# A change to a kernel

A Trainium2 kernel in raw Bass. Each change is traced through the code before it is run; then its result is given, and at the end why.

## The inputs

The reference program's inputs, by name, type and shape:

~~~text
L0_attn_X: float32 [1, 1024, 256]
L0_attn_ln_w: float32 [256]
L0_attn_ln_b: float32 [256]
L0_attn_W_in: float32 [256, 768]
L0_attn_W_out: float32 [256, 256]
L0_ffn_Wg: float32 [8, 256, 256]
L0_ffn_Wu: float32 [8, 256, 256]
L0_ffn_Wd: float32 [8, 256, 256]
L0_ffn_Ga: float32 [2, 256, 64]
L0_ffn_Gb: float32 [2, 64, 256]
L0_ffn_Ua: float32 [2, 256, 64]
L0_ffn_Ub: float32 [2, 64, 256]
L0_ffn_Da: float32 [2, 256, 64]
L0_ffn_Db: float32 [2, 64, 256]
L0_ffn_Wr: float32 [256, 8]
L0_ffn_temperature: float32 [1]
L1_attn_Wq: float32 [256, 2048]
L1_attn_Wk: float32 [256, 2048]
L1_attn_Wv: float32 [256, 2048]
L1_attn_Wb: float32 [256, 16]
L1_attn_bb: float32 [16]
L1_attn_Wg: float32 [256, 2048]
L1_attn_Wo: float32 [2048, 256]
L1_attn_qconv_w: float32 [2048, 4]
L1_attn_qconv_b: float32 [2048]
L1_attn_kconv_w: float32 [2048, 4]
L1_attn_kconv_b: float32 [2048]
L1_attn_qn_w: float32 [128]
L1_attn_qn_b: float32 [128]
L1_attn_kn_w: float32 [128]
L1_attn_kn_b: float32 [128]
L1_ffn_gate_weight: float32 [16, 256]
L1_ffn_gate_up_weights: float32 [16, 352, 256]
L1_ffn_down_weights: float32 [16, 256, 176]
L1_ffn_shared_gate_up: float32 [704, 256]
L1_ffn_shared_down: float32 [256, 352]
~~~

## The kernel

This version passes the check below. Parts that the changes do not touch are left out, as marked.

~~~python
import math
from contextlib import ExitStack
import numpy as np
import concourse.bass as bass
import concourse.mybir as mybir
F32 = mybir.dt.float32
F32R = mybir.dt.float32r
BF16 = mybir.dt.bfloat16
ALU = mybir.AluOpType
ACT = mybir.ActivationFunctionType
AX = mybir.AxisListType.X
P = 128
# ... lines 13 to 15 left out
DK = D // P
HALF = 512
EPS = 1e-5
class Scope:
# ... lines 20 to 26 left out
    def sb(self, name, shape, dt=F32):
        return self.ctx.enter_context(self.nc.sbuf_tensor(f"{self.tag}_{name}", shape, dt))
    def ps(self, name, shape, dt=F32):
        return self.ctx.enter_context(self.nc.psum_tensor(f"{self.tag}_{name}", shape, dt))
# ... lines 31 to 45 left out
FE = 256
# ... lines 47 to 53 left out
MROWS = 2
SLOTS = 8
VW = 32
CW = DH + 1
GROUP = 4
NGROUP = NH // GROUP
SIDE = GROUP * DH
BLOCK_ROWS = ((0, 2 * DH), (2 * DH, DH))
SIDE_ROWS = P // 2
QUARTER = T // 4
class GoldenFirst:
    def __init__(self, ring, w_out, w_out_loaded, raw_loaded, parts, sums, later, a_loaded):
        self.both_sums, self.later, self.a_loaded = sums, later, a_loaded
        self.sums = [sums[:, n * HALF:(n + 1) * HALF] for n in range(2)]
        flat = later[:, :, :].rearrange("p a t -> p (a t)")
        self.a = flat[:, 0:3 * FK * P].rearrange("p (m k t) -> p m k t", m=3, k=FK)
        self.b = flat[:, 3 * FK * P:6 * FK * P].rearrange("p (m f) -> p m f", m=3)
        self.ring, self.w_out, self.w_out_loaded, self.raw_loaded = ring, w_out, w_out_loaded, raw_loaded
        self.high = [parts[0][:, b, :].rearrange("p (m k f) -> p m k f", m=2, k=DK) for b in range(2)]
        self.ctx_parts = [parts[1][:, n, :] for n in range(2)]
def attention_block(nc, x, xn, context, ident, neg_half, xT, tables, parts, w_v, sources, golden, golden_sources):
    x_tiles, ln_w, ln_b, w_in, rope_table = sources
    w_v, w_out_high = w_v
    temps = [golden.ring[b][0][:, :, :, :].rearrange("p m k f -> p m (k f)") for b in range(2)]
    load_w_out, load_low_rank, load_ring = golden_sources
    with Scope(nc, "attn") as s:
        ln_rows, inner_wb = s.sb("ln_rows", [2 * DK, P]), s.sb("inner_wb", [P, 2, DK])
        rope = s.sb("rope", [P, NT, 2, ROT // 2])
        half_scale = s.sb("half_scale", [P, 1])
        w_qk, w_swap = s.sb("w_qk", [P, DK, NGROUP, 2 * SIDE]), s.sb("w_swap", [P, DK, 2 * SIDE])
        stats, mean_var = s.sb("stats", [P, NT, 6]), s.sb("mean_var", [P, NT, 2])
        var, rstd, shift = s.sb("var", [P, NT, 2]), s.sb("rstd", [P, NT, 2]), s.sb("shift", [P, NT])
        v = s.sb("v", [P, NT, NH, VW])
        q_stack, k_stack = s.sb("q_stack", [P, SLOTS, HALF], F32R), s.sb("k_stack", [P, SLOTS, T], F32R)
        minus_ones = s.sb("minus_ones", [MROWS, T], F32R)
        row_max = [s.sb(f"row_max{b}", [P, NT]) for b in range(2)]
        max_tok = s.sb("max_tok", [P, 2, MROWS, NT // 2], F32R)
        max_rows = s.sb("max_rows", [MROWS * NT, P], F32R)
        probs = s.sb("probs", [P, PB, T])
        later = golden.later
        ctx_T = [s.sb(f"ctx_T{b}", [P, QUARTER]) for b in range(2)]
        whole, inv = s.sb("whole", [P, 2, 2, 4, CW]), s.sb("inv", [P, 2, 2, 4])
        ps_pair1, ps_pair2 = s.ps("rows_q1", [P, T]), s.ps("rows_k01", [P, T])
        ps_tile = [golden.both_sums, ps_pair1, ps_pair2]
        ps_q = [b[:, n * HALF:(n + 1) * HALF] for b in ps_tile[0:2] for n in range(2)]
        ps_k = [ps_pair2[:, n * HALF:(n + 1) * HALF] for n in range(2)] + [s.ps("rows_k2", [P, HALF])[:, :]]
        ps_ctx = s.ps("ctx", [P, HALF])
        sums = ps_ctx[:, 0:QUARTER]
        inner = probs[:, 0:2, :].rearrange("p a (c d) -> p (a c) d", d=D)
        rope_rows = [probs[:, 2 + n, :].rearrange("p (c d) -> p c d", c=NT) for n in range(2)]
        turned = [b[:, :].rearrange("p (k t) -> p k t", k=DK) for b in (ps_ctx, ps_q[3], ps_ctx, ps_q[3])]
        ps_table = [[ps_q[0], ps_q[1]], [ps_q[2], ps_k[0]]]
        ps_first = [[ps_k[1], ps_k[2]], [ps_k[0], ps_q[2]]]
        ps_ln = ps_k[1][:, 0:2 * DK]
        ps_v = [ps_q[0], ps_q[1], ps_k[1], ps_k[2]]
        sem = s.sem
        const_zeroed, const_ready = sem("const_zeroed"), sem("const_ready")
        x_loaded = [sem(f"x_loaded{j}") for j in range(4)]
        rope_loaded, ln_loaded, first_loaded, rest_loaded, v_loaded = (
            sem(n) for n in ("rope_loaded", "ln_loaded", "first_loaded", "rest_loaded", "v_loaded"))
        ln_turned, ln_copied = sem("ln_turned"), sem("ln_copied")
        var_ready, rstd_ready, inner_ready, x_turned, xT_ready = (
            sem(n) for n in ("var_ready", "rstd_ready", "inner_ready", "x_turned", "xT_ready"))
        shift_ready, rope_ready, table_turned, table_ready = (
            sem(n) for n in ("shift_ready", "rope_ready", "table_turned", "table_ready"))
        w_swapped, projected, v_projected, v_ones, v_copied = (
            sem(n) for n in ("w_swapped", "projected", "v_projected", "v_ones", "v_copied"))
        rotated, high_done, low_done = (sem(n) for n in ("rotated", "high_done", "low_done"))
        pieced, piece_copied, prepared = (sem(n) for n in ("pieced", "piece_copied", "prepared"))
        swapped = [sem(f"swapped{half}") for half in range(2)]
        stacked = [sem(f"stacked{b}") for b in range(SLOTS)]
        scored_q, maxed = sem("scored_q"), sem("maxed")
        ones_ready, ones_stacked = sem("ones_ready"), sem("ones_stacked")
        max_split, max_turned, max_copied, max_stacked = (
            sem(n) for n in ("max_split", "max_turned", "max_copied", "max_stacked"))
        scored_k, exped = sem("scored_k"), sem("exped")
        summed, ctx_copied = sem("summed"), sem("ctx_copied")
        early_turned, early_high, early_split, ring_high, w_out_split = (
            sem(n) for n in ("early_turned", "early_high", "early_split", "ring_high", "w_out_split"))
        ctx_turned, ctx_taken, inverted, normed = (sem(n) for n in ("ctx_turned", "ctx_taken", "inverted", "normed"))
# ... lines 134 to 140 stand in the diff
        SWAPPED_AFTER = {1: 2, 2: 3, 6: 4, 7: 5}
        PREPARED_AFTER = {0: 0, 1: 1, 2: 2, 3: 3, 7: 4, 8: 5}
        FIRST_STACKED, FIRST_MAX_IN = 3, 3
        NORM_AT = {1: range(4, 6), 2: range(6, 8)}
        W_OUT_AFTER, LOW_RANK_AFTER, RING_AFTER = 10, 13, 14
        EARLY_AT = {Q_ROUNDS: (("turn", 0),), Q_ROUNDS + 1: (("rows", 0), ("rows", 1)),
                    Q_ROUNDS + 2: (("project", 0), ("project", 1)), Q_ROUNDS + 3: (("turn", 1),)}
        def rounds():
            for q in range(ROUNDS_ALL):
                k, w = q - K_LAG, q - W_LAG
                yield (q, q if q < Q_ROUNDS else None, k if 0 <= k < Q_ROUNDS else None, w if 0 <= w < Q_ROUNDS else None)
        def head_at(q, lag):
            h, r = divmod(q - lag, ROUNDS)
            return h if r == 0 and 0 <= h < NH else None
        def tile_bank(n):
            return n % 3 if n < 2 * PIECES else n % 2
        tile_before = {n: max((m for m in range(n) if tile_bank(m) == tile_bank(n)), default=None) for n in range(2 * Q_ROUNDS)}
        K_SIDES = ((0, 1), (1, 1), (0, 0), (1, 0))
# ... lines 159 to 170 stand in the diff
        ring_first = ring.index(("exped", 1))
# ... lines 172 to 179 stand in the diff
            if n in (ring_first, ring_first + 1):
                return None
            return ring[ring_first - 1] if n == ring_first + 2 else ring[before] if before >= 0 else None
        def plain_half(n):
            return temps[n][:, 0, :] if n < 2 else later[:, n - 2, :]
        def stack_block(eng, h, m, block):
            first, n = BLOCK_ROWS[block]
            at = m * SIDE + h % GROUP * DH
            src = parts[h // GROUP % 2][at:at + DH, :, :].bitcast(F32)
            for side in range(2):
                rows = slice(side * SIDE_ROWS + first, side * SIDE_ROWS + first + n)
                cols = slice(side * HALF, (side + 1) * HALF)
                if m == 0 and block == 0:
                    out, part = q_stack[rows, h % SLOTS, :], src[:, 0:1, cols].to_broadcast((DH, 2, HALF))
                elif m == 0:
                    out, part = q_stack[rows, h % SLOTS, :], src[:, 1, cols]
                elif block == 0:
                    out, part = k_stack[rows, h % SLOTS, :], src[:, :, :]
                else:
                    out, part = k_stack[rows, h % SLOTS, :], src[:, 0, :]
                eng.dma_start(out.bitcast(F32), part).then_inc(stacked[h % SLOTS], 16)
        def stack_first_q(eng, side, block):
            first, n = BLOCK_ROWS[block]
            rows = slice(side * SIDE_ROWS + first, side * SIDE_ROWS + first + n)
            src = parts[0][0:DH, block, side * HALF:(side + 1) * HALF].bitcast(F32)
            if block == 0:
                src = src.rearrange("p (o t) -> p o t", o=1).to_broadcast((DH, 2, HALF))
            eng.dma_start(q_stack[rows, 0, :].bitcast(F32), src).then_inc(stacked[0], 16)
        def stack_first_k(eng, half, side, block):
            first, n = BLOCK_ROWS[block]
            rows = slice(side * SIDE_ROWS + first, side * SIDE_ROWS + first + n)
            cols = slice(half * HALF, (half + 1) * HALF)
            src = parts[0][SIDE:SIDE + DH, :, cols] if block == 0 else parts[0][SIDE:SIDE + DH, 0, cols]
            eng.dma_start(k_stack[rows, 0, cols].bitcast(F32), src.bitcast(F32)).then_inc(stacked[0], 16)
        def swap_rows(eng, n):
            for e in range(2):
                eng.dma_start(temps[n % 2][e:P:2, 1, :], plain_half(n)[1 - e:P:2, :]).then_inc(swapped[n % 2], 16)
        def all_stacked(h):
            return 16 * (4 * len(BLOCK_ROWS) * (h // SLOTS + 1) + (4 if h % SLOTS == 0 else 0))
        with nc.Block() as block:
            @block.sync
            def _(sp):
                def stack_head(h):
                    if h >= SLOTS:
                        sp.wait_ge(scored_k, 2 * NT * (h - SLOTS + 1))
                    for n in range(len(BLOCK_ROWS)):
                        for m in range(2):
                            stack_block(sp, h, m, n)
                def swap(n):
                    sp.wait_ge(piece_copied, n + 1)
                    sp.wait_ge(prepared, n - 1)
                    swap_rows(sp, n)
                def load_x(j):
                    sp.dma_start(x[:, 2 * j:2 * j + 2, :], x_tiles[:, 2 * j:2 * j + 2, :]).then_inc(x_loaded[j], 16)
                load_x(0)
                load_x(1)
                load_x(2)
                load_x(3)
                for m in range(2):
                    sp.dma_start(w_qk[:, :, 0, m * SIDE:(m + 1) * SIDE], w_in[:, :, m * D:m * D + SIDE]).then_inc(first_loaded, 16)
                sp.dma_start(w_v[:, :, :], w_in[:, :, 2 * D:3 * D]).then_inc(v_loaded, 16)
                for m in range(2):
                    for k in range(DK):
                        sp.dma_start(w_qk[:, k, 1:NGROUP, m * SIDE:(m + 1) * SIDE],
                                     w_in[:, k, m * D + SIDE:(m + 1) * D].rearrange("p (g d) -> p g d", d=SIDE))\
                            .then_inc(rest_loaded, 16)
                sp.wait_ge(low_done, 1)
                for side in range(2):
                    stack_first_k(sp, 0, side, 0)
                stack_first_q(sp, 0, 1)
                sp.wait_ge(high_done, 2)
                stack_first_q(sp, 1, 0)
                sp.wait_ge(low_done, 2)
                stack_first_k(sp, 1, 0, 0)
                stack_first_q(sp, 1, 1)
                stack_head(1)
                stack_head(2)
                for h in range(NH):
                    sp.wait_ge(max_copied, h + 1)
                    for side in range(2):
# ... lines 260 to 353 left out
                                   base=0, pattern=[[-1, P]], channel_multiplier=1).then_inc(const_ready, 1)
                rope_tables()
                power(0)
                power(1)
                swap_weights()
                power(2)
                power(3)
                pool.drain()
                for h in range(NH):
                    split_maxima(h)
                    if h in PREPARED_AFTER:
                        prepare(PREPARED_AFTER[h])
                    if h >= 3:
                        weigh_ctx(h - 3)
                    if h == NH - 2:
                        split_w_out()
                for h in (NH - 3, NH - 2, NH - 1):
                    weigh_ctx(h)
            @block.tensor
            def _(pe):
                def turn_table(n, half):
                    if n == 0 and half == 0:
                        pe.wait_ge(const_ready, 1)
                        pe.wait_ge(rope_ready, 1)
                    for c in range(4):
                        i = pe.transpose(ps_table[n][half][:, c * P:(c + 1) * P], rope_rows[n][:, 4 * half + c, :], ident[:, :])
                    i.then_inc(table_turned, 1)
                def turn_ln():
                    pe.wait_ge(ln_loaded, 32)
                    pe.transpose(ps_ln, ln_rows[:, :], ident[0:2 * DK, 0:2 * DK]).then_inc(ln_turned, 1)
                def turn_inner(j):
                    pe.wait_ge(inner_ready, j + 1)
                    if j >= 2:
                        pe.wait_ge(xT_ready, j - 1)
                    for c in range(2):
                        for k in range(DK):
                            i = pe.transpose(turned[j][:, k, c * P:(c + 1) * P], inner[:, 2 * j + c, k * P:(k + 1) * P],
                                             ident[:, :])
                    i.then_inc(x_turned, 1)
                def project(out, w, cols):
                    for k in range(DK):
                        i = pe.matmul(out, w[:, k, :], xT[:, k, cols], start=(k == 0),
                                      stop=(k == DK - 1))
                    return i
                def project_first(half, m):
                    pe.wait_ge(xT_ready, 2 * half + 2)
                    if half == 0 and m == 0:
                        pe.wait_ge(first_loaded, 32)
                    if half == 0 and m == 1:
                        pe.wait_ge(w_swapped, DK)
                    if half == 1 and m == 0:
                        pe.wait_ge(table_ready, 4)
                    project(ps_first[half][m][:, :], (w_qk[:, :, 0, :], w_swap)[m], slice(half * HALF, (half + 1) * HALF))\
                        .then_inc(projected, 1)
                def project_values(n):
                    pe.wait_ge(v_loaded, 16)
                    if n >= 2:
                        pe.wait_ge(rotated, 1)
                    for c in range(2):
                        for k in range(DK):
                            i = pe.matmul(ps_v[n][:, c * D:(c + 1) * D], xT[:, k, (2 * n + c) * P:(2 * n + c + 1) * P],
                                          w_v[:, k, :], start=(k == 0), stop=(k == DK - 1))
                    i.then_inc(v_projected, 1)
                def ring_free(job):
                    before = ring_before(job)
                    if before is not None:
                        done = {"exped": exped, "ctx_taken": ctx_taken, "piece_copied": piece_copied, "max_copied": max_copied}
                        pe.wait_ge(done[before[0]], before[1])
                    return ring_bank(job)
                def project_piece(n):
                    if n == 0:
                        pe.wait_ge(rest_loaded, 64)
                        pe.wait_ge(v_copied, 4)
                    out = ring_free(("piece_copied", n + 1))
                    for k in range(DK):
                        i = pe.matmul(out, w_qk[:, k, 1 + n // 2, :], xT[:, k, n % 2 * HALF:(n % 2 + 1) * HALF], start=(k == 0),
                                      stop=(k == DK - 1))
                        if n == FIRST_MAX_IN and k == 0:
                            turn_max(0)
                    i.then_inc(pieced, 1)
# ... lines 434 to 446 stand in the diff
                def score_rows_q(q, side, half):
                    h, r = divmod(q, ROUNDS)
                    n = 2 * q + side
                    if r == 0 and side == 0 and half == 0:
                        pe.wait_ge(stacked[h % SLOTS], all_stacked(h))
                    if half == 0 and n == 0:
                        pe.wait_ge(v_copied, 2)
                    if half == 0 and n == 2:
                        pe.wait_ge(v_copied, 3)
                    if half == 0 and tile_before[n] is not None:
                        pe.wait_ge(maxed, tile_before[n] + 1)
                    rows = slice(side * SIDE_ROWS, side * SIDE_ROWS + QROWS)
                    pe.matmul(ps_tile[tile_bank(n)][:, half * HALF:(half + 1) * HALF],
                              q_stack[rows, h % SLOTS, r * P:(r + 1) * P],
                              k_stack[rows, h % SLOTS, half * HALF:(half + 1) * HALF], start=True, stop=True)\
                        .then_inc(scored_q, 1)
                def score_rows_k(k, n):
                    h, r = divmod(k, ROUNDS)
                    odd, side = K_SIDES[n]
                    if r == 0 and n == 0:
                        pe.wait_ge(max_stacked, 16 * 2 * (h + 1))
                        if h == 0:
                            pe.wait_ge(ones_stacked, 16 * 2)
                            pe.wait_ge(maxed, 2 * PIECES)
                    out = ring_free(("exped", 4 * k + n + 1))
                    rows = slice(side * SIDE_ROWS, side * SIDE_ROWS + QROWS + MROWS)
                    t = 2 * r + odd
                    pe.matmul(out, k_stack[rows, h % SLOTS, t * P:(t + 1) * P], q_stack[rows, h % SLOTS, :],
                              start=True, stop=True).then_inc(scored_k, 1)
                def weigh(w, odd):
                    h, r = divmod(w, ROUNDS)
                    t = 2 * r + odd
                    pe.wait_ge(exped, 4 * w + 3 + odd)
                    if t == 0 and h >= 1:
                        pe.wait_ge(ctx_copied, h)
                    for j in range(4):
                        i = pe.matmul(sums[j * VW:(j + 1) * VW, :], v[:, t, h, :],
                                      probs[:, (2 * w + odd) % PB, j * QUARTER:(j + 1) * QUARTER],
                                      start=(t == 0), stop=(t == NT - 1))
                    i.then_inc(summed, 1)
                def turn_early(half):
                    if half == 0:
                        pe.wait_ge(maxed, 2 * Q_ROUNDS)
                        pe.wait_ge(normed, NH // 2)
                    else:
                        pe.wait_ge(early_split, 1)
                    for c in range(4):
                        i = pe.transpose(ps_q[2][:, c * P:(c + 1) * P], context[:, 4 * half + c, 0:P], ident[:, :])
                    i.then_inc(early_turned, 1)
                def add_rows(j):
                    for c in range(2):
                        pe.matmul(ps_q[j][:, c * D:(c + 1) * D], ident[:, :], xn[:, 2 * j + c, :], start=(c == 0), stop=False)
                def project_early(j):
                    if j == 0:
                        pe.wait_ge(early_split, 1)
                        pe.wait_ge(w_out_split, 1)
                    for c in range(2):
                        rows = slice((2 * j + c) * P, (2 * j + c + 1) * P)
                        matmul3(pe, ps_q[j][:, c * D:(c + 1) * D], [q[:, rows] for q in golden.ctx_parts],
                                [q[:, 0, :] for q in (w_out_high, golden.w_out[1])], False, False)
                turn_table(0, 0)
                turn_table(0, 1)
                turn_ln()
                turn_inner(0)
                turn_table(1, 0)
                turn_inner(1)
                turn_table(1, 1)
                project_first(0, 0)
                turn_inner(2)
                turn_inner(3)
                project_first(0, 1)
                project_first(1, 0)
                project_first(1, 1)
                for n in range(3):
                    project_values(n)
                for n, q, k, w in rounds():
                    if k is None and q is not None:
                        for half in range(2):
                            for side in range(2):
                                score_rows_q(q, side, half)
                    if k is not None:
                        for p in range(2):
                            if q is not None:
                                score_rows_q(q, 0, p)
# ... lines 531 to 538 stand in the diff
                                score_rows_q(q, 1, p)
                            score_rows_k(k, 2 + p)
                    if w is not None:
                        weigh(w, 1)
                    if n == 0:
# ... lines 544 to 549 stand in the diff
                        {"turn": turn_early, "rows": add_rows, "project": project_early}[what](j)
            @block.scalar
            def _(act):
                def copy_table(n, half):
                    act.wait_ge(table_turned, 2 * n + half + 1)
                    act.activation(tables[:, n, half * HALF:(half + 1) * HALF], ps_table[n][half][:, :], ACT.Copy,
                                   scale=half_scale[:, 0:1]).then_inc(table_ready, 1)
                def copy_ln():
                    act.wait_ge(ln_turned, 1)
                    act.activation(inner_wb[:, :, :].rearrange("p n k -> p (n k)"), ps_ln, ACT.Copy).then_inc(ln_copied, 1)
                def copy_xT(j):
                    act.wait_ge(x_turned, j + 1)
                    if j == 0:
                        act.wait_ge(ln_copied, 1)
                    for k in range(DK):
                        i = act.activation(xT[:, k, 2 * j * P:(2 * j + 2) * P], turned[j][:, k, :], ACT.Identity,
                                           scale=inner_wb[:, 0, k:k + 1], bias=inner_wb[:, 1, k:k + 1])
                    i.then_inc(xT_ready, 1)
                def high(half):
                    cols = slice(half * HALF, (half + 1) * HALF)
                    act.wait_ge(rotated, half + 1)
                    act.activation(parts[0][:, 0, cols], temps[half][:, 0, :], ACT.Copy).then_inc(high_done, 1)
                def copy_values(n):
                    act.wait_ge(v_projected, n + 1)
                    if n == 0:
                        act.wait_ge(v_ones, 1)
                    for c in range(2):
                        i = act.activation(v[:, 2 * n + c, :, 0:DH],
                                           ps_v[n][:, c * D:(c + 1) * D].rearrange("p (h d) -> p h d", h=NH), ACT.Copy)
                    i.then_inc(v_copied, 1)
                def norm_x(c):
                    if c == 0:
                        act.wait_ge(shift_ready, 1)
                    act.activation(xn[:, c, :], x[:, c, :], ACT.Identity, scale=rstd[:, c, 0:1], bias=shift[:, c:c + 1])
                def copy_piece(n):
                    act.wait_ge(pieced, n + 1)
                    if n < 2:
                        act.wait_ge(low_done, n + 1)
# ... lines 588 to 593 stand in the diff
                    act.wait_ge(summed, NT * (h + 1))
                    if h >= 2:
                        act.wait_ge(ctx_turned, h - 1)
                    act.activation(ctx_T[h % 2][:, :], sums, ACT.Copy).then_inc(ctx_copied, 1)
                def take_ctx(h):
# ... lines 599 to 605 stand in the diff
                    if n < 2 and 2 * k + odd >= PB:
                        act.wait_ge(summed, 2 * k + odd - PB + 1)
                    act.wait_ge(scored_k, 4 * k + n + 1)
                    act.activation(probs[:, (2 * k + odd) % PB, side * HALF:(side + 1) * HALF],
                                   ring_bank(("exped", 4 * k + n + 1)), ACT.Exp).then_inc(exped, 1)
                def stack_ones():
                    act.wait_ge(ones_ready, 1)
                    for side in range(2):
                        at = side * SIDE_ROWS + QROWS
                        ones = minus_ones[:, :].bitcast(F32).rearrange("p (o t) -> p o t", o=1).to_broadcast((MROWS, SLOTS, T))
                        act.dma_start(k_stack[at:at + MROWS, :, :].bitcast(F32), ones).then_inc(ones_stacked, 16)
                act.dma_start(rope[:, :, :, :], rope_table).then_inc(rope_loaded, 16)
                for n, rows in enumerate((ln_w, ln_b)):
                    act.dma_start(ln_rows[n * DK:(n + 1) * DK, :], rows).then_inc(ln_loaded, 16)
                copy_ln()
                copy_table(0, 0)
                copy_xT(0)
                copy_table(0, 1)
                copy_xT(1)
                copy_table(1, 0)
                copy_table(1, 1)
                copy_xT(2)
                copy_xT(3)
                high(0)
                act.wait_ge(high_done, 1)
                for side in range(2):
                    stack_first_k(act, 0, side, 1)
                stack_first_q(act, 0, 0)
                high(1)
                act.wait_ge(high_done, 2)
                for side in range(2):
                    stack_first_k(act, 1, side, 1)
                act.wait_ge(low_done, 2)
                stack_first_k(act, 1, 1, 0)
                for n in range(3):
                    copy_values(n)
                stack_ones()
                for c in range(4):
                    norm_x(c)
                for n, q, k, w in rounds():
                    if head_at(n, COPY_LAG) is not None:
                        copy_ctx(head_at(n, COPY_LAG))
# ... lines 648 to 655 stand in the diff
                    if n == 0:
# ... lines 657 to 662 stand in the diff
                            act.wait_ge(piece_copied, PIECE_AT[n] + 1)
                            swap_rows(act, PIECE_AT[n])
                    for c in NORM_AT.get(n, ()):
                        norm_x(c)
            @block.vector
            def _(dve):
                def variance(j):
                    dve.wait_ge(x_loaded[j], 16)
                    tiles = slice(2 * j, 2 * j + 2)
                    for c in (2 * j, 2 * j + 1):
                        dve.bn_stats(stats[:, c, :], x[:, c, :])
                    dve.drain()
                    for c in (2 * j, 2 * j + 1):
                        dve.bn_aggr(mean_var[:, c, :], stats[:, c, :])
                    dve.drain()
                    dve.tensor_scalar(var[:, tiles, 0], mean_var[:, tiles, 1], EPS, None, ALU.add)
                    dve.tensor_scalar(var[:, tiles, 1], mean_var[:, tiles, 1], 1.0 + EPS, EPS * EPS, ALU.mult, ALU.add)\
                        .then_inc(var_ready, 1)
                def norm(j):
                    dve.wait_ge(rstd_ready, j + 1)
                    for c in (2 * j, 2 * j + 1):
                        i = dve.tensor_scalar(inner[:, c, :], x[:, c, :], mean_var[:, c, 0:1], rstd[:, c, 1:2], ALU.subtract,
                                              ALU.mult)
                    i.then_inc(inner_ready, 1)
                def product(half, m):
                    cols = slice(half * HALF, (half + 1) * HALF)
                    if half == 0 and m == 0:
                        dve.wait_ge(table_ready, 4)
                    dve.wait_ge(projected, 2 * half + m + 1)
                    dve.tensor_tensor(temps[half][:, m, :], ps_first[half][m][:, :], tables[:, m, cols], ALU.mult)
                def rotate(half):
                    dve.drain()
                    dve.tensor_tensor(temps[half][:, 0, :], temps[half][:, 0, :], temps[half][:, 1, :], ALU.add)\
                        .then_inc(rotated, 1)
                def low(half):
                    cols = slice(half * HALF, (half + 1) * HALF)
                    dve.wait_ge(high_done, half + 1)
                    dve.tensor_tensor(parts[0][:, 1, cols], temps[half][:, 0, :], parts[0][:, 0, cols].bitcast(F32), ALU.subtract)\
                        .then_inc(low_done, 1)
                def row_maxima(q, side):
                    h, r = divmod(q, ROUNDS)
                    n = 2 * q + side
                    if r == 0 and side == 0 and h >= 2:
                        dve.wait_ge(max_split, h - 1)
                    dve.wait_ge(scored_q, 4 * (q + 1) if side or q < K_LAG else 4 * q + 2)
                    tile = r + side * ROUNDS
                    dve.tensor_reduce(row_max[h % 2][:, tile:tile + 1], ps_tile[tile_bank(n)][:, :], axis=AX, op=ALU.max)\
                        .then_inc(maxed, 1)
                def norm_ctx(h):
                    dve.wait_ge(ctx_taken, h + 1)
                    if h >= 2:
                        dve.wait_ge(normed, h - 1)
                    dve.reciprocal(inv[:, h % 2, :, :], whole[:, h % 2, :, :, DH]).then_inc(inverted, 1)
                def split_ring(b):
                    raw, low = (q[:, :, :, :] for q in golden.ring[b])
                    high = golden.high[b]
                    dve.wait_ge(golden.raw_loaded[b], 32)
                    dve.tensor_copy(high, raw).then_inc(ring_high, 1)
                    dve.wait_ge(ring_high, b + 1)
                    dve.tensor_tensor(low, raw, high.bitcast(F32), ALU.subtract)
                def split_early(half):
                    cols = slice(half * HALF, (half + 1) * HALF)
                    high, low = (q[:, cols] for q in golden.ctx_parts)
                    dve.wait_ge(early_turned, half + 1)
                    dve.tensor_copy(high, ps_q[2][:, :]).then_inc(early_high, 1)
                    dve.wait_ge(early_high, half + 1)
                    dve.tensor_tensor(low, ps_q[2][:, :], high.bitcast(F32), ALU.subtract).then_inc(early_split, 1)
                dve.memset(minus_ones[:, :].bitcast(F32), -1.0).then_inc(ones_ready, 1)
                dve.memset(v[:, :, :, DH:VW].rearrange("p a b c -> p (a b) c"), 0.0)
                dve.drain()
                dve.memset(v[:, :, :, DH:DH + 1].rearrange("p a b c -> p (a b) c"), 1.0).then_inc(v_ones, 1)
                variance(0)
                variance(1)
                norm(0)
                variance(2)
                norm(1)
                variance(3)
                norm(2)
                norm(3)
                dve.scalar_tensor_tensor(shift[:, :], mean_var[:, :, 0], -1.0, rstd[:, :, 0], ALU.mult, ALU.mult)\
# ... lines 743 to 751 left out
                for n, q, k, w in rounds():
                    if q is not None:
                        row_maxima(q, 0)
                        row_maxima(q, 1)
                        if head_at(n, NORM_LAG) is not None:
                            norm_ctx(head_at(n, NORM_LAG))
# ... lines 758 to 765 left out
class Tail:
# ... lines 767 to 791 left out
        both = slice(2 * j, 2 * j + 2)
# ... lines 793 to 797 left out
    def dve_second(self, dve, j, x_free=None):
        dve.wait_ge(self.first_rstd, j + 1)
        if x_free is not None:
# ... lines 801 to 818 left out
        both = slice(2 * j, 2 * j + 2)
# ... lines 820 to 856 left out
RING = 3
# ... lines 858 to 881 left out
def golden_programs(nc, ident, neg_half, x, xn, context, x_parts, first, w_out_high, w_down_high_last, experts_raw, weights, earlier, w_dram, prefetch, used_numbers):
    Wg, Wu, Wd, Wr, temperature = weights
    ring, fixed, raw_loaded = experts_raw
    high, ctx_early, w_out_low = first.high, first.ctx_parts, first.w_out[1]
    with Scope(nc, "gold") as s:
# ... lines 887 to 907 left out
        bank = banks[4:8] + banks[0:4]
# ... lines 909 to 917 left out
        ctx_turned, ctx_high_done, ctx_low_done = sem("ctx_turned"), sem("ctx_high_done"), sem("ctx_low_done")
# ... lines 919 to 937 left out
        def raw_of(load):
            return fixed[load - 6][0] if load in (6, 7) else ring[stream_of(load) % RING][0]
# ... lines 940 to 945 left out
        def low_of(load):
            return fixed[load - 6][1] if load in (6, 7) else ring[stream_of(load) % RING][1]
    def sp_program(sp):
# ... lines 949 to 951 left out
        def stream(n, visits):
            sp.wait_ge(up_done, FK * visits)
            load_expert(STREAMED[n % 6], ring[n % RING][0], raw_loaded[n % RING])
# ... lines 955 to 964 left out
        load_expert(STREAMED[2], ring[2][0], raw_loaded[2])
# ... lines 966 to 981 left out
    def pe_program(pe, linear):
        def turn_context(h):
            for c in range(4):
                i = pe.transpose(bank[2 * h + 1][:, c * P:(c + 1) * P], context[:, 4 * h + c, P:2 * P], ident[:, :])
            i.then_inc(ctx_turned, 1)
# ... lines 987 to 1105 left out
    def act_program(act, linear):
        def split_high(load):
            n = stream_of(load)
            if n is None:
# ... lines 1110 to 1114 left out
        def context_high(h):
            act.wait_ge(ctx_turned, h + 1)
# ... lines 1117 to 1401 left out
class LinearAttention:
# ... lines 1403 to 1441 left out
        bank = [self.pair[2][:, h * HALF:(h + 1) * HALF].rearrange("p (n c h) -> p n c h", c=NT, h=LH) for h in range(2)]
# ... lines 1443 to 1570 left out
    def pe(self, pe):
# ... lines 1572 to 1590 left out
        def rows_k(h):
# ... lines 1592 to 1594 left out
            elif h == 1:
# ... lines 1596 to 1644 left out
        def score(h, stats_of=None):
            pe.wait_ge(self.q_T_done, h + 1)
            pe.wait_ge(self.k_T_done, h + 1)
            for c in range(NT):
                if c == NT // 2 and stats_of is not None:
# ... lines 1650 to 2142 left out
class TopRouter:
    def __init__(self, s, ident, gate_weight, earlier, x_parts, w_dram, space, scratch, banks, gw_ps):
        self.ident, self.gate_weight, self.earlier, self.x_parts, self.w_dram = ident, gate_weight, earlier, x_parts, w_dram
# ... lines 2146 to 2154 left out
        (self.loaded, self.gw_turned, self.gw_copied, self.rows_scored, self.rows_copied, self.scored, self.shifted,
         self.exped, self.w_ready, self.turned, self.rows_ready, self.stored) = (s.sem(name) for name in (
             "r_loaded", "gw_turned", "gw_copied", "rows_scored", "rows_copied", "scored", "shifted",
             "exped", "w_ready", "turned", "rows_ready", "stored"))
# ... lines 2159 to 2194 left out
    def act_exp(self, act):
        act.wait_ge(self.shifted, 1)
        act.activation(self.w[:, :, :], self.w[:, :, :], ACT.Exp).then_inc(self.exped, 1)
# ... lines 2198 to 2205 left out
    def dve_steps(self, dve):
# ... lines 2207 to 2210 left out
        before = self.order[:, :, :].rearrange("p (o i) j -> p o i j", o=1).to_broadcast(shape)
# ... lines 2212 to 2215 left out
        dve.wait_ge(self.exped, 1)
# ... lines 2217 to 2261 left out
def late_programs(nc, ident, neg_half, x, x_parts, gated, w_o, space, router_sources, w_dram, weights, store, stored, linear):
    w_o_raw, w_o_low, w_o_loaded = w_o
    with Scope(nc, "late") as s:
# ... lines 2265 to 2282 left out
        bank = [s.ps(f"bank{n}", [P, HALF]) for n in range(8)]
# ... lines 2284 to 2287 left out
        gate_weight, earlier = router_sources
# ... lines 2289 to 2507 left out
        def act_program(act):
            def sum_part(p, n):
# ... lines 2510 to 2512 left out
                elif u < W_RING:
# ... lines 2514 to 2743 left out
def network(nc, a, rope_table, earlier_table, out):
# ... lines 2745 to 2754 left out
    with Scope(nc, "net") as net:
# ... lines 2756 to 2759 left out
        with Scope(nc, "early") as early:
# ... lines 2761 to 2785 left out
            with Scope(nc, "s0") as s:
                xn = s.sb("xn", [P, NT, D])
                w_outs, golden_loaded = over(nc, s, "w_out", [P, DK, D]), s.sem("golden_loaded")
                ring = [over(nc, s, f"ring{b}", [P, 2, DK, FE]) for b in range(RING - 1)]
# ... lines 2790 to 2793 left out
                first = GoldenFirst(ring, w_outs, golden_loaded, raw_loaded, parts, s.ps("sum", [P, 2 * HALF]),
# ... lines 2795 to 2804 left out
                def load_ring(sp):
                    for b in range(RING - 1):
                        for m, W in enumerate((a["L0_ffn_Wg"], a["L0_ffn_Wu"])):
                            sp.dma_start(ring[b][0][:, m, :, :], by_tiles(W[STREAMED[b]])).then_inc(raw_loaded[b], 16)
# ... lines 2809 to 2813 left out
                ring.append(over(nc, s, "ring2", [P, 2, DK, FE]))
                fixed = [over(nc, s, f"fixed{e}", [P, 2, DK, FE]) for e in range(NL)]
                golden = golden_programs(nc, ident, neg_half, x, xn, context, x_parts, first, w_v[1],
                             parts[1][:, :, :].rearrange("p m (a d) -> p (m a) d", d=D), (ring, fixed, raw_loaded),
# ... lines 2818 to 2865 left out
~~~

## The check

Each version is built for the chip and then run in the instruction-level simulator with its race detector on. The run must end, and the outputs must be finite and agree with the reference within bounds. A version can fail by a data race, a semaphore race, a deadlock, NaN or inf, wrong values, a read of memory that it has not written, or a refusal by the build. The simulator fills memory that was never written with NaN and refuses most reads of bytes that still belong to an earlier tile.

## Change 1, to the kernel above

~~~diff
--- before.py
+++ after.py
@@ -134,7 +134,8 @@
         ROUNDS = NT // 2
         Q_ROUNDS = ROUNDS * NH
         K_LAG, W_LAG = 7, 8
-        MAX_LAG, COPY_LAG, TURN_LAG, NORM_LAG = ROUNDS, W_LAG + ROUNDS, W_LAG + ROUNDS + 1, W_LAG + ROUNDS + 2
+        MAX_LAG, COPY_LAG, TURN_LAG, NORM_LAG = ROUNDS, W_LAG + ROUNDS, W_LAG + ROUNDS, W_LAG + ROUNDS + 2
+        CTX_COLS = slice(P, 3 * P)
         ROUNDS_ALL = ROUNDS * (NH - 1) + TURN_LAG + 1
         PIECES = 6
         PIECE_AT = {n + 1: n for n in range(PIECES)}
@@ -159,12 +160,10 @@
         ring = []
         for q, _, k, _ in rounds():
             if k is not None:
-                ring += [("exped", 4 * k + 1), ("exped", 4 * k + 2)]
+                ring += [("exped", 4 * k + n + 1) for n in range(4)]
             if head_at(q, TURN_LAG) is not None:
                 ring.append(("ctx_taken", head_at(q, TURN_LAG) + 1))
-            if k is not None:
-                ring += [("exped", 4 * k + 3), ("exped", 4 * k + 4)]
-            if head_at(q, MAX_LAG):
+            elif head_at(q, MAX_LAG):
                 ring.append(("max_copied", head_at(q, MAX_LAG) + 1))
             if q in PIECE_AT:
                 ring.append(("piece_copied", PIECE_AT[q] + 1))
@@ -172,8 +171,11 @@
         def ring_bank(job):
             n = ring.index(job)
             return ps_k[2 if n < ring_first else (n - ring_first) % 3]
+        def max_job(h):
+            behind = h - (TURN_LAG - MAX_LAG) // ROUNDS
+            return ("ctx_taken", behind + 1) if behind >= 0 else ("max_copied", h + 1)
         def max_bank(h):
-            return ring_bank(("max_copied", h + 1)) if h else ps_ctx[:, :]
+            return ring_bank(max_job(h)) if h else ps_ctx[:, :]
         def ring_before(job):
             n = ring.index(job)
             before = n - 1 if n <= ring_first + 2 else n - 3
@@ -434,13 +436,13 @@
                 def turn_max(h):
                     pe.wait_ge(max_split, h + 1)
                     if h:
-                        ring_free(("max_copied", h + 1))
+                        ring_free(max_job(h))
                     out = max_bank(h)
                     pe.transpose(out[0:MROWS * NT, 0:P], max_tok[:, :, :, :].rearrange("p b m c -> p (b m c)").bitcast(F32),
                                  ident[:, :]).then_inc(max_turned, 1)
                 def turn_ctx(h):
                     pe.wait_ge(ctx_copied, h + 1)
-                    out = ring_free(("ctx_taken", h + 1))
+                    out = ring_free(("ctx_taken", h + 1))[:, CTX_COLS]
                     for c in range(2):
                         i = pe.transpose(out[:, c * P:(c + 1) * P], ctx_T[h % 2][:, c * P:(c + 1) * P], ident[:, :])
                     i.then_inc(ctx_turned, 1)
@@ -531,8 +533,6 @@
                             score_rows_k(k, p)
                     if w is not None:
                         weigh(w, 0)
-                    if head_at(n, TURN_LAG) is not None:
-                        turn_ctx(head_at(n, TURN_LAG))
                     if k is not None:
                         for p in range(2):
                             if q is not None:
@@ -544,6 +544,8 @@
                         project_values(3)
                     if head_at(n, MAX_LAG):
                         turn_max(head_at(n, MAX_LAG))
+                    if head_at(n, TURN_LAG) is not None:
+                        turn_ctx(head_at(n, TURN_LAG))
                     if n in PIECE_AT:
                         project_piece(PIECE_AT[n])
                     for what, j in EARLY_AT.get(n, ()):
@@ -588,6 +590,8 @@
                     act.activation(plain_half(n), ring_bank(("piece_copied", n + 1)), ACT.Copy).then_inc(piece_copied, 1)
                 def copy_max(h):
                     act.wait_ge(max_turned, h + 1)
+                    if max_job(h)[0] == "ctx_taken":
+                        act.wait_ge(ctx_turned, max_job(h)[1])
                     act.activation(max_rows[:, :], max_bank(h)[0:MROWS * NT, 0:P], ACT.Copy)\
                         .then_inc(max_copied, 1)
                 def copy_ctx(h):
@@ -599,7 +603,7 @@
                     act.wait_ge(ctx_turned, h + 1)
                     if h >= 2:
                         act.wait_ge(normed, h - 1)
-                    view = ring_bank(("ctx_taken", h + 1))[:, 0:2 * P].rearrange("p (c s w) -> p c s w", c=2, s=4)
+                    view = ring_bank(("ctx_taken", h + 1))[:, CTX_COLS].rearrange("p (c s w) -> p c s w", c=2, s=4)
                     act.activation(whole[:, h % 2, :, :, :], view[:, :, :, 0:CW], ACT.Copy).then_inc(ctx_taken, 1)
                 def exp(k, n):
                     odd, side = K_SIDES[n]
@@ -648,8 +652,6 @@
                     if k is not None:
                         exp(k, 0)
                         exp(k, 1)
-                    if head_at(n, TURN_LAG) is not None:
-                        take_ctx(head_at(n, TURN_LAG))
                     if k is not None:
                         exp(k, 2)
                         exp(k, 3)
@@ -657,6 +659,8 @@
                         copy_values(3)
                     if head_at(n, MAX_LAG) is not None:
                         copy_max(head_at(n, MAX_LAG))
+                    if head_at(n, TURN_LAG) is not None:
+                        take_ctx(head_at(n, TURN_LAG))
                     if n in PIECE_AT:
                         copy_piece(PIECE_AT[n])
                         if PIECE_AT[n] < 2:
~~~

### Trace

1. The hunks in order.
 - Constants: `TURN_LAG` goes from 13 to 12 and `CTX_COLS = slice(P, 3 * P)` is new. `ROUNDS_ALL` falls by one.
 - `ring` list: four exps in a row, then `ctx_taken`, or else `max_copied`, then the piece.
 - `max_job`/`max_bank`: a max transpose may share the bank of a ctx job.
 - `turn_max`, `turn_ctx`: `ring_free(max_job(h))`; ctx output moves to columns 128 to 383.
 - PE loop: `turn_ctx` moves to after `turn_max`.
 - ACT: `copy_max` gains a wait on `ctx_turned`; `take_ctx` reads `CTX_COLS` and moves to after `copy_max`.

2. Sizes. `DK = 2` follows from the projections and `QUARTER = 256`, so D = 256, T = 1024, NT = 8. `w_in` slices of 192 columns over three groups give SIDE = 64, DH = 16, NH = 16. So ROUNDS = 4, Q_ROUNDS = 64, MAX_LAG = 4, COPY_LAG = TURN_LAG = 12, NORM_LAG = 14, `ROUNDS_ALL` = 60 + 12 + 1 = 73, rounds 0 to 72. The last weigh is w = 63 at round 71; `copy_ctx(15)` and `turn_ctx(15)` fall at round 72, inside. `norm_ctx` in the printed loop stops with `q` at 63 (head 12 at 62); heads 13 to 15 must be in lines 758 to 765, left out.

3. Does `max_job` name an existing ring job? `behind = h - 8 // 4 = h - 2`. Max head h runs at round 4h + 4, ctx head g at 4g + 12, equal when g = h - 2. Head 1, round 8: no ctx, `elif` adds `("max_copied", 2)`, and `max_job(1)` gives just that. Head 2, round 12: `ctx_taken 1`. Head 15, round 64: `ctx_taken 14`, added at round 64 by head 13. Rounds 68 and 72 hold ctx jobs only. Head 0 uses `ps_ctx` and has no job; `head_at` returns 0, falsy. Every `ring.index` finds its entry.

4. Does list order match PE order? In a k round PE issues `score_rows_k` for n = 0, 1, 2, 3, then `turn_max`, `turn_ctx`, `project_piece`. The list has e1 to e4, then the ctx or max job, then the piece. Pieces run at rounds 1 to 6 and k begins at 7, so `ring_first = 6`, as the special cases assume: jobs 6 and 7 are free of the ring and guarded by `maxed, 2 * PIECES` = 12, whose tiles 0 to 11 are the last to use `ps_pair2`. Job 8 waits for `piece_copied` 6.

5. Bank reuse. At round 12 the ctx job waits three jobs back, `exped` for e2 of that round. `turn_max(2)` takes that wait first and `turn_ctx(0)` repeats it harmlessly. In round 13, e3 reuses the bank and waits on `ctx_taken 1`. Could `copy_max(2)` still be reading then? ACT issues `copy_max` before `take_ctx`, and the Trainium skill's PSUM page calls ScalarE a strict FIFO queue, so the increment on `take_ctx` comes behind it. At round 72 k is `None`: three back from `ctx_taken 16` lie `ctx_taken 15`, then e4 and e3 of k = 63, so it waits on e3, `exped` 255, already given at round 70.

6. Bank conflict: can ACT read the max columns while PE writes the ctx columns of the same bank? The Trainium skill says that PE and ACT on one bank and quadrant collide even on disjoint columns. `copy_max(2)` executes `act.wait_ge(ctx_turned, max_job(h)[1])`, value 1; `turn_ctx(0)` increments on its second transpose, and matmuls finish in program order. Both transposes are done before the read. For head 1 nothing else goes into that bank until `max_copied` 2. No overlap remains.

7. Written bits. Transposes put max into [0:16, 0:128] and ctx into [:, 128:384]. Any clearing by a later transpose affects bits, not data, and nothing accumulates in that bank afterwards without `start`; `sums` accumulates in `ps_ctx`, outside the ring. All columns read were written: the view covers 256 columns, split as 2 × 4 × 32, of which 17 are taken; `copy_max` reads exactly its 16 × 128. 384 is within 512 columns.

8. Does the new wait close a circle? Round 12 on ACT: `copy_ctx(0)` (`summed` 8, given by round 11), exps, `copy_max(2)`, `take_ctx(0)`. On PE: `weigh` with t = 0 of head 1 waits for `ctx_copied` 1, given at the round's start. `turn_max(2)` waits for `max_split` 3, needing maxima of rounds 8 to 11. `turn_ctx(0)` waits for `ctx_copied` 1 and e2. None of these needs `copy_max(2)`, so ACT's wait is met. With the old ACT place of `take_ctx`, before e3, nothing had depended on it inside the round.

9. `take_ctx` runs a round earlier: is `normed` available? Head 2 at round 20 waits for `normed` 1, from `weigh_ctx(0)`. Pool issues it after `split_maxima(3)`, which needs rounds up to 15; DVE's `norm_ctx(0)` is at round 14 and needs `ctx_taken` 1 from round 12. Head 13, round 64, needs `normed` 12: `weigh_ctx(11)` follows `split_maxima(14)`, rounds to 59, and `norm_ctx(11)` is at 58. Head 14 at 68 needs `weigh_ctx(12)`, after `split_maxima(15)`, with `norm_ctx(12)` at 62. Head 15 needs `norm_ctx(13)`, in the left-out tail, which was needed before as well.

10. Other buffers. `ctx_T[h % 2]` is rewritten after `ctx_turned >= h - 1`, and `whole[h % 2]` after `normed >= h - 1`. `max_rows` for head h is rewritten after `max_turned`, which PE gives after `score_rows_k` had waited for the former head's `max_stacked` at round 4h + 3. That chain is unmoved.

11. Delay of maxima: `copy_max(2)` in round 12 feeds the stacking DMA needed by `score_rows_k` of head 2 at round 15. PE is blocked there only by work that has already been issued, so this costs time at most.

12. Early work at rounds 64 to 67 writes `ps_q` banks, not the ring. `turn_early(0)` needs `normed` 8, from `weigh_ctx(7)` in Pool's iteration 10. All semaphores touched rise on one engine each, so no wait can be met by foreign increments.

13. Weighing: no fault found. The riskiest access is `copy_max` reading a bank that `turn_ctx` also writes; `act.wait_ge(ctx_turned, max_job(h)[1])` closes it, and the `ctx_taken` ring wait closes reuse. What remains open is the left-out DVE tail. The forecast is that the version will pass.

Verdict before the run: it passes the check (chance of passing: 91 in 100).

### Result

The version passed the check. It also gave the right result on a Trainium2 chip.

## Why change 1 passed

A near version failed with a data race:

~~~text
PsumBankConflict: PSUM bank conflict (core 0): Activation READ(attn_rows_k01) and the earlier PE WRITE(attn_rows_k01) both use PSUM bank 5, partitions 0-31, and nothing orders them: the earlier instruction is PE instruction #190 and engine Activation is only synchronized with PE instructions through #188.
Prior Instruction I-811 :  PE Matmult out=[dt.float32@attn_rows_k01_set+768:[[1024, 128], [1, 128]]] in=[dt.float32@net_ident_set:[[128, 128], [1, 128]], dt.float32@attn_ctx_T0_set+128:[[256, 128], [1, 128]]] start_tensor_calc=True stop_tensor_calc=True is_transpose=True tile_size=(128, 128) tile_position=(0, 0)  update:S[attn_ctx_turned]++1
[cut]
~~~

From that version to this one:

~~~diff
--- before.py
+++ after.py
@@ -591,4 +591,6 @@
                 def copy_max(h):
                     act.wait_ge(max_turned, h + 1)
+                    if max_job(h)[0] == "ctx_taken":
+                        act.wait_ge(ctx_turned, max_job(h)[1])
                     act.activation(max_rows[:, :], max_bank(h)[0:MROWS * NT, 0:P], ACT.Copy)\
                         .then_inc(max_copied, 1)
~~~

`turn_max(2)` and `turn_ctx(0)` now share one ring bank, because `max_job(2)` is `("ctx_taken", 1)`. The list puts that job at index 31 with `ring_first` at 6, so (31 − 6) % 3 = 1 and the bank is `ps_k[1]`, the upper half of `rows_k01`. PE issues the ctx transposes right after the max transpose, so without a further wait they can write that bank while ACT's `copy_max` reads the max columns.

Disjoint columns give no protection. The PSUM skill page puts the hazard at bank × quadrant and says two engines there at once collide. `max_turned` covers only the max transpose. The added `act.wait_ge(ctx_turned, max_job(h)[1])` holds the read until the second ctx transpose has finished; the skill has matmuls completing in order.

The near version lacked those two lines. Its message blames a PE transpose of `ctx_T0` at `+768`, which is 512 + 128 + 128: the second transpose of `turn_ctx`. ACT was synchronized only through #188, likely the max transpose, while this write is #190. The printed part of the message does not name the ACT instruction; it is `copy_max`, as the only lines that differ stand before its read and `take_ctx` already waits on `ctx_turned`.

Before the change each max from head 1 on had its own ring job, and `max_copied` guarded reuse. Now, from head 2 on, `take_ctx` follows `copy_max` on ACT's FIFO queue, so `ctx_taken` covers both reads.

The trace in hindsight. Step 6 decided it, naming the collision on disjoint columns and the wait that orders it.

Step 5 is false: "three back from `ctx_taken 16` lie `ctx_taken 15`, then e4 and e3". `ctx_taken 15` enters at round 68, and rounds 69 and 70 add eight exps after it. Three back is e2 of k = 63, so the wait is `exped` 254, not 255. Reuse stays safe.

Step 3 is false in "Rounds 68 and 72 hold ctx jobs only": round 68 also holds `exped` 245 to 248. Round 72 does hold only its ctx job.

Steps 2 and 9 rested on the left-out DVE tail for `norm_ctx(13)` to `norm_ctx(15)`. The simulator pass and, separately, the right result on the chip settle that doubt for this version.

To carry over. When two PE outputs are merged into one PSUM bank at disjoint columns, check that a ScalarE reader of the first waits for the last PE write to that bank and quadrant, or that the later PE write waits for that reader, and that the semaphore freeing the bank comes after every reader.
